# A change to a kernel

A Trainium2 kernel in Tile for eight cores. Each change is traced through the code before it is run; then its result is given, and at the end why.

## The inputs

From the reference program:

~~~python
kernel_name = 'mk_adaln_d1_jaxref_r4_ba4b26'
~~~

The reference program's inputs, by name, type and shape, before any split over the cores:

~~~text
L0_attn_inputs: bfloat16 [8, 1024, 256]
L0_attn_w_in: bfloat16 [768, 256]
L0_attn_w_out: bfloat16 [256, 256]
L0_attn_b_out: bfloat16 [256]
L0_ffn_W_r: bfloat16 [256, 256]
L0_ffn_W_k: bfloat16 [256, 256]
L0_ffn_W_v: bfloat16 [256, 256]
L0_ffn_mu_r: bfloat16 [256]
L0_ffn_mu_k: bfloat16 [256]
L0_c: bfloat16 [8, 256]
L0_wmod: bfloat16 [256, 1536]
~~~

## The kernel

This version passes the check below. Parts that the changes do not touch are left out, as marked.

~~~python
import concourse.bass as bass
import concourse.tile as tile
from concourse import mybir
from concourse.libnrt import ArmIdentity, get_dma_mask_from_physical, logical_to_physical_core_id
BF = mybir.dt.bfloat16
F32 = mybir.dt.float32
ALU = mybir.AluOpType
ACT = mybir.ActivationFunctionType
AX = ("core_a", "core_b", "hbm")
NB = 8
H, HD = 16, 16
EPS = 1e-5
def input_shard_spec():
    return {"L0_attn_inputs": (AX, None, None), "L0_c": (AX, None)}
def _target(arm):
    base = arm.logical - arm.logical % 8
    phys = logical_to_physical_core_id(base)
    return phys, ArmIdentity(phys, n=128).pa
def kernel(tc, ins, outs):
    nc = tc.nc
    x_d, w_in_d, w_out_d, b_out_d = (ins[k] for k in ("L0_attn_inputs", "L0_attn_w_in", "L0_attn_w_out", "L0_attn_b_out"))
    wr_d, wk_d, wv_d = ins["L0_ffn_W_r"], ins["L0_ffn_W_k"], ins["L0_ffn_W_v"]
    mur_d, muk_d, c_d, wmod_d = ins["L0_ffn_mu_r"], ins["L0_ffn_mu_k"], ins["L0_c"], ins["L0_wmod"]
    out_d = outs[0]
    RING = 2
    DVE_RATE, PE_RATE = 0.9, 0.32
    ACCS = 1
    LAG = 4
    import contextlib
    with contextlib.ExitStack() as st:
        cst = st.enter_context(tc.sbuf_pool(name="cst", bufs=1))
        wk = st.enter_context(tc.sbuf_pool(name="wk", bufs=8))
        pp = st.enter_context(tc.sbuf_pool(name="pp", bufs=LAG + 4))
        ps_s = st.enter_context(tc.psum_pool(name="ps_s", bufs=RING))
        ps_a = st.enter_context(tc.psum_pool(name="ps_a", bufs=ACCS))
        ps_m = st.enter_context(tc.psum_pool(name="ps_m", bufs=8 - ACCS - 2 * RING))
        st.enter_context(tc.manual_schedule())
        xs = cst.tile([128, NB, 256], BF, name="xs")
        xv = x_d[0, :, :].rearrange("(b p) d -> p b d", p=128)
        win = cst.tile([128, 6, 256], BF, name="win")
        wiv = w_in_d[:, :].rearrange("(k p) d -> p k d", p=128)
        wmod = cst.tile([128, 2, 1536], BF, name="wmod")
        wmv = wmod_d[:, :].rearrange("(k p) e -> p k e", p=128)
        ccol = cst.tile([128, 2], BF, name="ccol")
        bcol = cst.tile([128, 2], BF, name="bcol")
        mur = cst.tile([128, 2], BF, name="mur")
        muk = cst.tile([128, 2], BF, name="muk")
        wout = cst.tile([128, 2, 256], BF, name="wout")
        wr = cst.tile([128, 2, 256], BF, name="wr")
        wkk = cst.tile([128, 2, 256], BF, name="wkk")
        wv = cst.tile([128, 2, 256], BF, name="wv")
# ... lines 52 to 63 left out
        onesb = cst.tile([128, 512], BF, name="onesb")
        nc.vector.memset(onesb[:], 1.0)
        ident = cst.tile([128, 128], BF, name="ident")
        nc.gpsimd.affine_select(out=ident[:], in_=onesb[:, 0:128], compare_op=ALU.is_equal, fill=0.0, base=0,
                                pattern=[[-1, 128]], channel_multiplier=1)
        neghalf = cst.tile([128, 4], F32, name="neghalf")
        nc.gpsimd.memset(neghalf[:], -0.5)
        hm8 = cst.tile([128, 8], F32, name="hm8")
# ... lines 72 to 76 left out
        hm = cst.tile([128, 4], F32, name="hm")
        nc.vector.tensor_tensor(out=hm[:], in0=hm8[:, 0:4], in1=hm8[:, 4:8], op=ALU.add)
        KT = cst.tile([128, 2, 1024], BF, name="KT")
        QM = cst.tile([128, 2, 2, 4, 128], BF, name="QM")
        QM8 = cst.tile([128, NB - 2, 2, 8, 128], BF, name="QM8")
        V = cst.tile([128, NB, H, HD + 1], BF, name="V")
        h2T = cst.tile([128, 2, 1026], BF, name="h2T")
        xb = cst.tile([128, NB, 256], BF, name="xb")
        y = cst.tile([128, NB, 256], BF, name="y")
        rec = cst.tile([128, NB, H], F32, name="rec")
        recv = cst.tile([128, 8, NB, 256], BF, name="recv")
        flag = cst.tile([1, 16], F32, name="flag")
        flags = cst.tile([1, 8, 16], F32, name="flags")
        flagi = cst.tile([1, 1], mybir.dt.int32, name="flagi")
        def warm(out, n):
            nc.tensor.matmul(out, lhsT=onesb[:, 0:128], rhs=onesb[:, 0:n], start=True, stop=True, skip_group_check=True)
        wu = ps_s.tile([128, 512], F32, name="wu", tag="S")
        for _ in range(6):
            warm(wu[:], 512)
        sil = cst.tile([128, 2, 2], BF, name="sil")
        def mod_col(out, m):
            for k in range(2):
                for s in range(2):
                    nc.tensor.matmul(out, lhsT=wmod[:, k, m * 128:(m + 1) * 128], rhs=sil[:, k, s:s + 1],
                                     start=(k + s == 0), stop=(k + s == 2))
        modT = cst.tile([128, 12], F32, name="modT")
        winT = cst.tile([128, 2, 768], BF, name="winT")
        def ln_stats(src, name):
            st6 = wk.tile([128, 6], F32, name=name + "st", tag=name + "st")
            nc.vector.bn_stats(out=st6[:], in_=src)
            mv = wk.tile([128, 2], F32, name=name + "mv", tag=name + "mv")
            nc.vector.bn_aggr(out=mv[:], in_=st6[:])
            ve = wk.tile([128, 1], F32, name=name + "ve", tag=name + "ve")
            nc.vector.tensor_scalar(out=ve[:], in0=mv[:, 1:2], scalar1=EPS, scalar2=None, op0=ALU.add)
            rs = wk.tile([128, 1], F32, name=name + "rs", tag=name + "rs")
            nc.gpsimd.tensor_tensor(out=rs[:], in0=ve[:], in1=neghalf[:, 0:1], op=ALU.pow)
            return mv[:, 0:1], rs[:]
        mv1 = cst.tile([128, NB, 2], F32, name="mv1")
        ve1 = cst.tile([128, NB], F32, name="ve1")
        rs1 = cst.tile([128, NB], F32, name="rs1")
        def ln1_moments(i):
            st6 = wk.tile([128, 6], F32, name="l1st", tag="l1st")
            nc.vector.bn_stats(out=st6[:], in_=xs[:, i, :])
            nc.vector.bn_aggr(out=mv1[:, i, :], in_=st6[:])
        def ln1_rstd(lo, hi):
            nc.vector.tensor_scalar(out=ve1[:, lo:hi], in0=mv1[:, lo:hi, 1], scalar1=EPS, scalar2=None, op0=ALU.add)
            nc.gpsimd.tensor_tensor(out=rs1[:, lo:hi], in0=ve1[:, lo:hi], in1=neghalf[:, 0:hi - lo], op=ALU.pow)
        def ln_apply(src, mv, rs, name):
            xn = wk.tile([128, 256], BF, name=name + "xn", tag=name + "xn")
            nc.vector.tensor_scalar(out=xn[:], in0=src, scalar1=mv, scalar2=rs, op0=ALU.subtract, op1=ALU.mult)
            return xn
        def to_T(xn, dst, sc, bi, name, act=False):
            pts = [ps_m.tile([128, 2, 128], BF, name=name, tag="m") for _ in range(2 if act else 1)] * (1 if act else 2)
            for k in range(2):
                nc.tensor.transpose(pts[k][:, k, :], xn[:, k * 128:(k + 1) * 128], ident[:])
            for k in range(2):
                if act and k == 0:
                    nc.scalar.activation(out=dst(k), in_=pts[k][:, k, :], func=ACT.Identity, scale=sc[:, k:k + 1], bias=bi[:, k:k + 1])
                else:
                    nc.vector.tensor_scalar(out=dst(k), in0=pts[k][:, k, :], scalar1=sc[:, k:k + 1], scalar2=bi[:, k:k + 1],
                                            op0=ALU.mult, op1=ALU.add)
        def prep(b, early=False):
            xn = []
            for i in (b, b + 1):
                xn.append(ln_apply(xs[:, i, :], mv1[:, i, 0:1], rs1[:, i:i + 1], "l1"))
                if not early and i == b:
                    yield 1, 0.26, 0
            yield 2, 0.64, 0.26
            hT = wk.tile([128, 2, 2, 128], BF, name="hT", tag="hT")
            pts = [ps_m.tile([128, 2, 2, 128], BF, name="phT", tag="m") for _ in range(2 if early else 1)] * (1 if early else 2)
            for k in range(2):
                for i in range(2):
                    nc.tensor.transpose(pts[k][:, k, i, :], xn[i][:, k * 128:(k + 1) * 128], ident[:])
            for k in range(2):
                sc, bi = modT[:, 2 + k:3 + k], modT[:, k:k + 1]
                if early and k == 0:
                    nc.scalar.activation(out=hT[:, k], in_=pts[k][:, k], func=ACT.Identity, scale=sc, bias=bi)
                else:
                    nc.vector.tensor_scalar(out=hT[:, k], in0=pts[k][:, k], scalar1=sc, scalar2=bi, op0=ALU.mult, op1=ALU.add)
            if early:
                yield
            else:
                yield 2, 0, 0.26
            tok = slice(b * 128, (b + 2) * 128)
            qk = []
            for s in range(2):
                pk = ps_m.tile([128, 2, 256], F32, name="pqk", tag="m")
                qk.append(pk)
                for g in range(2):
                    if not early and s + g:
                        yield 1, 0.6 * g, 0.26
                    for k in range(2):
                        nc.tensor.matmul(pk[:, g, :], lhsT=winT[:, k, s * 256 + g * 128:s * 256 + (g + 1) * 128],
                                         rhs=hT[:, k].rearrange("p b q -> p (b q)"), start=(k == 0), stop=(k == 1))
                if s == 0:
                    qT = wk.tile([128, 2, 256], BF, name="qT", tag="qT")
                    nc.vector.tensor_copy(out=qT[:], in_=pk[:])
                elif early:
                    nc.scalar.activation(out=KT[:, :, tok], in_=pk[:], func=ACT.Copy)
                else:
                    nc.vector.tensor_copy(out=KT[:, :, tok], in_=pk[:])
            q4 = qT[:].rearrange("p g (b q) -> p b g q", b=2)
            if early:
                nc.scalar.activation(out=QM[:, b:b + 2, :, 3, :], in_=q4, func=ACT.Copy, scale=hm[:, 3:4])
                for e in range(3):
                    nc.vector.tensor_scalar(out=QM[:, b:b + 2, :, e, :], in0=q4, scalar1=hm[:, e:e + 1], scalar2=None, op0=ALU.mult)
            else:
                for e in range(8):
                    if e % 2 == 0:
                        yield 1, 0.52, 0
                    nc.vector.tensor_scalar(out=QM8[:, b - 2:b, :, e, :], in0=q4, scalar1=hm8[:, e:e + 1], scalar2=None, op0=ALU.mult)
            yield 1, 0, 0.26
            pv = ps_m.tile([128, 2, 256], F32, name="pv", tag="m")
            for i in range(2):
                for k in range(2):
                    nc.tensor.matmul(pv[:, i, :], lhsT=hT[:, k, i, :], rhs=winT[:, k, 512:768], start=(k == 0), stop=(k == 1))
                if i == 0 and not early:
                    yield 1, 0.6, 0.26
            nc.vector.tensor_copy(out=V[:, b:b + 2, :, 0:HD], in_=pv[:].rearrange("p b (h d) -> p b h d", h=H))
        def ln1_late():
            for i in range(4, NB):
                ln1_moments(i)
                yield 1, 0.45, 0
            ln1_rstd(4, NB)
            yield 3, 0, 0
        W = {}
        gates = cst.tile([128, 4], F32, name="gates")
        mus = cst.tile([128, 8], F32, name="mus")
        bbc = cst.tile([128, 256], BF, name="bbc")
        def weights2():
            pm = ps_m.tile([128, 8], F32, name="pmod", tag="m")
# ... lines 208 to 215 left out
            for o, m, f in ((0, 4, 1.0), (2, 10, 0.5)):
                sg = cst.tile([128, 2], F32, name=f"sg{o}")
                nc.vector.tensor_scalar(out=sg[:], in0=modT[:, m:m + 2], scalar1=0.0, scalar2=2.0 * f, op0=ALU.is_ge, op1=ALU.mult)
                ab = cst.tile([128, 2], F32, name=f"ab{o}")
# ... lines 220 to 229 left out
            bg = cst.tile([128, 2], F32, name="bg")
            nc.vector.tensor_tensor(out=bg[:], in0=bcol[:], in1=gates[:, 0:2], op=ALU.mult)
            bls = []
            for k in range(2):
                bl = cst.tile([128, 128], BF, name=f"bl{k}")
# ... lines 235 to 237 left out
            pb = ps_m.tile([128, 256], F32, name="pb", tag="m")
# ... lines 239 to 242 left out
            def tr(src, name):
                pt = ps_m.tile([128, 2, 256], BF, name=name, tag="m")
                for k in range(2):
                    for e in range(2):
                        nc.tensor.transpose(pt[:, k, e * 128:(e + 1) * 128], src[:, e, k * 128:(k + 1) * 128], ident[:])
                return pt
            for src, o, name in ((wout, 0, "woT"), (wv, 2, "wvT")):
                g = cst.tile([128, 2, 256], BF, name=name + "g")
                for e in range(2):
                    nc.vector.tensor_scalar(out=g[:, e, :], in0=src[:, e, :], scalar1=gates[:, o + e:o + e + 1], scalar2=None, op0=ALU.mult)
                yield 1, 0.33, 0.26
                pt = tr(g, name + "p")
                t = cst.tile([128, 2, 256], BF, name=name)
                nc.vector.tensor_copy(out=t[:], in_=pt[:])
                W[name] = t
                yield 1, 0.4, 0
            for src, o, name in ((wkk, 4, "wkT"), (wr, 0, "wrT")):
                pt = tr(src, name + "p")
                W[name] = [cst.tile([128, 2, 256], BF, name=f"{name}{s}") for s in range(2)]
                for s in range(2):
                    for k in range(2):
                        nc.vector.tensor_scalar(out=W[name][s][:, k, :], in0=pt[:, k, :], scalar1=mus[:, o + 2 * s + k:o + 2 * s + k + 1], scalar2=None, op0=ALU.mult)
                yield 1, 1.03, 0.26
        A = {}
        def normalise(i, acc):
            nc.vector.reciprocal(out=rec[:, i, :], in_=acc[:, :, HD])
            A[i] = wk.tile([128, H, HD], BF, name="A", tag="A")
            nc.vector.tensor_tensor(out=A[i][:], in0=acc[:, :, 0:HD], in1=rec[:, i, :].unsqueeze(2).to_broadcast([128, H, HD]), op=ALU.mult)
        def post(i, tail=False):
            gap = 2 if i < 6 else 1
            pt = ps_m.tile([128, 2, 128], BF, name="paT", tag="m")
            Af = A[i][:].rearrange("p h d -> p (h d)")
            for k in range(2):
                nc.tensor.transpose(pt[:, k, :], Af[:, k * 128:(k + 1) * 128], ident[:])
            aT = wk.tile([128, 2, 128], BF, name="aT", tag="aT")
            nc.vector.tensor_copy(out=aT[:], in_=pt[:])
            for b in ([0, 1] if i == 0 else [i + 1] if i + 1 < NB else []):
                nc.gpsimd.tensor_tensor(out=xb[:, b, :], in0=xs[:, b, :], in1=bbc[:], op=ALU.add)
            yield gap, 0.34, 0.26
            po = ps_m.tile([128, 256], F32, name="po", tag="m")
            for k in range(2):
                nc.tensor.matmul(po[:], lhsT=aT[:, k, :], rhs=W["woT"][:, k, :], start=(k == 0), stop=(k == 1))
            x1 = wk.tile([128, 256], BF, name="x1", tag="x1")
            nc.vector.tensor_tensor(out=x1[:], in0=po[:], in1=xb[:, i, :], op=ALU.add)
            if not tail:
                yield 1, 0.5, 0
            stats = ln_stats(x1[:], "l2")
            yield 2, 0.26, 0
            xn = ln_apply(x1[:], *stats, "l2")
            yield gap, 0.5, 0.13
            o = 2 + i * 128
            to_T(xn, lambda k: h2T[:, k, o:o + 128], modT[:, 8:10], modT[:, 6:8], "ph2T", act=tail)
            pk = ps_m.tile([128, 2, 128], F32, name="pfk", tag="m")
            kr = wk.tile([128, 2, 128], BF, name="kr", tag="kr")
            k2 = wk.tile([128, 2, 128], BF, name="k2", tag="k2")
            for d in range(2):
                yield 1 if d else gap, 0.34 * d, 0.26
                n = 0
                for s in range(2):
                    for k in range(2):
                        nc.tensor.matmul(pk[:, d, :], lhsT=W["wkT"][s][:, k, d * 128:(d + 1) * 128], rhs=h2T[:, k, o - s:o - s + 128], start=(n == 0), stop=(n == 3))
                        n += 1
            nc.vector.tensor_scalar(out=kr[:], in0=pk[:], scalar1=0.0, scalar2=None, op0=ALU.max)
            nc.vector.tensor_tensor(out=k2[:], in0=kr[:], in1=kr[:], op=ALU.mult)
            pr = ps_m.tile([128, 256], F32, name="pfr", tag="m")
            n = 0
            for s in range(2):
                yield 1, 0, 0.26
                for k in range(2):
                    nc.tensor.matmul(pr[:], lhsT=h2T[:, k, o - s:o - s + 128], rhs=W["wrT"][s][:, k, :], start=(n == 0), stop=(n == 3))
                    n += 1
            t = wk.tile([128, 256], BF, name="t", tag="t")
            nc.scalar.activation(out=t[:], in_=pr[:], func=ACT.Tanh, scale=0.5)
            yield gap, 0.34, 0.26
            pv = ps_m.tile([128, 256], F32, name="pfv", tag="m")
            for d in range(2):
                nc.tensor.matmul(pv[:], lhsT=k2[:, d, :], rhs=W["wvT"][:, d, :], start=(d == 0), stop=(d == 1))
            u = wk.tile([128, 256], BF, name="u", tag="u")
            nc.vector.scalar_tensor_tensor(out=u[:], in0=t[:], scalar=1.0, in1=pv[:], op0=ALU.add, op1=ALU.mult)
            nc.vector.tensor_tensor(out=y[:, i, :], in0=x1[:], in1=u[:], op=ALU.add)
        ov = out_d[:, :, :].rearrange("r (b p) d -> p r b d", p=128)
        with tc.collective(replica_groups=[list(range(8))], shared_outs=[recv[:], flags[:]], sems=NB + 1) as cc:
            def send(i, cc=cc):
                for arm in tc.SwitchCoreId([mybir.EngineType.Pool, mybir.EngineType.SP], n=128):
                    phys, pa = _target(arm)
                    r = arm.logical % 8
                    if r:
                        cc.remote_dma(recv[:, r, i, :], y[:, i, :], remote_sem=cc.sems[i], pid=pa.pnc, routing_id=pa.rid,
                                      dma_engine_mask=get_dma_mask_from_physical(int(arm), phys))
                    else:
                        if i == 0:
                            cc.wait_entry_barrier(synchronizes=[recv[:]])
                        tot = 0
                        for q in range(int(arm) // 8 * 8, int(arm) // 8 * 8 + 8):
                            if q != int(arm):
                                tot += bin(get_dma_mask_from_physical(q, int(arm))).count("1")
                        cc.wait_inc(cc.sems[i], tot, acquire=[recv[:, 1:8, i, :]])
                        nc.sync.dma_start(out=ov[:, 0, i, :], in_=y[:, i, :])
                        nc.sync.dma_start(out=ov[:, 1:8, i, :], in_=recv[:, 1:8, i, :])
            ext = cst.tile([128, 4], F32, name="ext")
            def extremes(part):
                r = rec[:, 0:NB - 1, :] if part == 0 else rec[:, NB - 1, :]
                r = r.rearrange("p b h -> p (b h)") if part == 0 else r
                nc.vector.tensor_reduce(out=ext[:, part:part + 1], in_=r, op=ALU.max, axis=mybir.AxisListType.X)
                nc.vector.tensor_reduce(out=ext[:, 2 + part:3 + part], in_=r, op=ALU.min, axis=mybir.AxisListType.X)
            def tell():
                extremes(1)
                low = wk.tile([128, 2], F32, name="low", tag="low")
                nc.vector.tensor_scalar(out=low[:], in0=ext[:, 2:4], scalar1=1e-25, scalar2=None, op0=ALU.is_lt)
                bad = wk.tile([128, 2], BF, name="bad", tag="bad")
                nc.vector.scalar_tensor_tensor(out=bad[:], in0=ext[:, 0:2], scalar=1e25, in1=low[:], op0=ALU.is_gt, op1=ALU.add)
                yield 1, 0.1, 0.1
                pf = ps_m.tile([1, 16], F32, name="pflag", tag="m")
                for k in range(2):
                    nc.tensor.matmul(pf[:], lhsT=bad[:, k:k + 1], rhs=onesb[:, 0:16], start=(k == 0), stop=(k == 1))
                nc.vector.tensor_copy(out=flag[:], in_=pf[:])
                cc.remote_dma_broadcast_einops(flags[:], flag[:], remote_sem=cc.sems[NB], repeat="R p f -> S p R f")
            units = [(i, j, g) for i in range(NB) for j in [i] + list(range(i)) for g in range(2)]
            N = len(units)
            first_of = {i: min(n for n, x in enumerate(units) if x[0] == i) for i in range(NB)}
            last_of = {i: max(n for n, x in enumerate(units) if x[0] == i) for i in range(NB)}
            acc = {}
            pend = {}
            def scores(n, whole=False):
                i, j, g = units[n]
                S = ps_s.tile([128, 2, 4, 128], F32, name="S", tag="S")
                for t in range(2):
                    b = 64 * t
                    if i < 2:
                        nc.tensor.matmul(S[:, t], lhsT=KT[b:b + 64, g, j * 128:(j + 1) * 128], rhs=QM[b:b + 64, i, g],
                                         start=True, stop=True, tile_position=(b, 0))
                    elif whole:
                        nc.tensor.matmul(S[:, t], lhsT=KT[:, g, j * 128:(j + 1) * 128], rhs=QM8[:, i - 2, g, 4 * t:4 * t + 4],
                                         start=True, stop=True)
                    else:
                        nc.tensor.matmul(S[:, t], lhsT=KT[b:b + 64, g, j * 128:(j + 1) * 128], rhs=QM8[b:b + 64, i - 2, g, 4 * t:4 * t + 4],
                                         start=True, stop=True, tile_position=(b, 0))
                P = pp.tile([128, 8, 128], BF, name="P", tag="P")
                nc.scalar.activation(out=P[:], in_=S[:].rearrange("p t e q -> p (t e) q"), func=ACT.Exp)
                if j == i:
                    nc.gpsimd.affine_select(out=P[:], in_=P[:], compare_op=ALU.is_ge, fill=0.0, base=0,
                                            pattern=[[0, 8], [1, 128]], channel_multiplier=-1)
                pend[n] = P
            def values(n):
                i, j, g = units[n]
                P = pend.pop(n)
                if n == first_of[i]:
                    acc[i] = ps_a.tile([128, H, HD + 1], F32, name="acc", tag="acc")
                for e in range(8):
                    h = g * 8 + e
                    nc.tensor.matmul(acc[i][:, h, :], lhsT=P[:, e, :], rhs=V[:, j, h, :],
                                     start=(n == first_of[i] and e == 0), stop=(n == last_of[i] and e == 7), skip_group_check=True)
                if n == last_of[i]:
                    normalise(i, acc.pop(i))
# ... lines 397 to 399 left out
            th = cst.tile([128, 2], F32, name="th")
            nc.scalar.activation(out=th[:], in_=ccol[:], func=ACT.Tanh, scale=0.5)
            ch = cst.tile([128, 2], F32, name="ch")
            nc.vector.tensor_scalar(out=ch[:], in0=ccol[:], scalar1=0.5, scalar2=None, op0=ALU.mult)
            silf = cst.tile([128, 2], F32, name="silf")
# ... lines 405 to 409 left out
            pT = ps_s.tile([128, 4, 256], BF, name="pwT", tag="S")
# ... lines 411 to 413 left out
            nc.scalar.activation(out=winT[:, :, 0:256].rearrange("p k (e f) -> p e k f", e=2),
                                 in_=pT[:, 0:2, :].rearrange("p e (k f) -> p e k f", k=2), func=ACT.Copy)
            wu = ps_s.tile([128, 512], F32, name="wu", tag="S")
            p01 = prep(0, True)
            next(p01)
            nc.vector.tensor_copy(out=winT[:, :, 256:512].rearrange("p k (e f) -> p e k f", e=2),
                                  in_=pT[:, 2:4, :].rearrange("p e (k f) -> p e k f", k=2))
            pm = ps_m.tile([128, 4], F32, name="pmod", tag="m")
            for m in range(4):
                mod_col(pm[:, m:m + 1], m)
            nc.vector.tensor_copy(out=modT[:, 0:2], in_=pm[:, 0:2])
            nc.vector.tensor_scalar(out=modT[:, 2:4], in0=pm[:, 2:4], scalar1=1.0, scalar2=None, op0=ALU.add)
            next(p01)
            ln1_moments(2)
            ln1_moments(3)
            ln1_rstd(2, 4)
            next(p01)
            pT2 = ps_m.tile([128, 2, 256], BF, name="pwT2", tag="m")
            for e in range(2):
                for k in range(2):
                    nc.tensor.transpose(pT2[:, e, k * 128:(k + 1) * 128], win[:, 4 + e, k * 128:(k + 1) * 128], ident[:])
            scores(0)
            scores(1)
            nc.vector.tensor_copy(out=winT[:, :, 512:768].rearrange("p k (e f) -> p e k f", e=2),
                                  in_=pT2[:].rearrange("p e (k f) -> p e k f", k=2))
            p23 = prep(2)
            next(p23)
            next(p23)
            for _ in p01:
                pass
            class Side:
                def __init__(self, name, gen, at, dve=0.3, pe=0.0):
                    self.name, self.gen, self.at, self.dve, self.pe = name, gen, at, dve, pe
            side = []
            done = {"p0"}
            sends = []
            credit = [1.2, 0.6]
            pe_used = [0]
            todo, hold = [], [0]
            def advance(x, now):
                credit[0] -= x.dve
                credit[1] -= x.pe
                pe_used[0] += x.pe
                try:
                    w, x.dve, x.pe = next(x.gen)
                    x.at = now + w
                except StopIteration:
                    side.remove(x)
                    done.add(x.name)
                    if x.name[0] == "o":
                        sends.append((now + 3, int(x.name[1:])))
            def step(now):
                for x in list(side):
                    if x.at <= now and (x.name[0] != "o" or "w" in done) and (x.name[0] != "p" or x.name == "p2" or "l" in done) and (x.name == "p4" or credit[0] > 0 and (x.pe == 0 or credit[1] > 0)):
                        advance(x, now)
            def flush_sends(now):
                for x in list(sends):
                    if x[0] <= now:
                        send(x[1])
                        sends.remove(x)
            for name, gen, at in (("l", ln1_late(), 3), ("p4", prep(4), 8), ("w", weights2(), 8), ("p6", prep(6), 24)):
                side.append(Side(name, gen, at))
            n = 2
            while n < N + LAG:
                fast = n < 14 or n > 46
                credit[0] = min(credit[0] + (1.3 if fast else DVE_RATE), 1.3)
                credit[1] = min(credit[1] + (0.6 if fast else PE_RATE), 0.6)
                for _ in range({2: 1, 3: 2, 4: 3, 5: 3, 6: 2, 7: 2}.get(n, 0)):
                    next(p23, None)
                if n < N:
                    i = units[n][0]
                    while i > 3 and f"p{i // 2 * 2}" not in done:
                        advance([x for x in side if x.name == f"p{i // 2 * 2}"][0], n)
                if n >= LAG:
                    todo.append(n - LAG)
                if n == N - 6:
                    extremes(0)
                if n == N + LAG - 1:
# ... lines 492 to 494 left out
                else:
                    for _ in range(2 if n < N else 9):
                        if not todo or hold[0] > 0:
                            break
                        m = todo.pop(0)
                        values(m)
                        if m == last_of[units[m][0]]:
                            credit[0] -= 0.5
                            if units[m][0] == NB - 1:
                                side.append(Side("t", tell(), n, 0.2, 0.13))
                            side.append(Side(f"o{units[m][0]}", post(units[m][0], units[m][0] == NB - 1), n + 1, 0.2, 0.13))
                            hold[0] = 1
                pe_used[0] = 0
                step(n)
                if n < N:
                    scores(n, pe_used[0] < 0.2)
                flush_sends(n)
                n += 1
            while side or sends:
                credit[:] = 9.0, 9.0
                step(n)
                flush_sends(n)
                n += 1
            cc.wait_inc(cc.sems[NB], 16, acquire=[flags[:]])
        worst = wk.tile([1, 1], F32, name="worst", tag="worst")
        nc.vector.tensor_reduce(out=worst[:], in_=flags[:].rearrange("p r f -> p (r f)"), op=ALU.max, axis=mybir.AxisListType.X)
        nc.vector.tensor_copy(out=flagi[:], in_=worst[:])
        unsafe = nc.values_load(flagi[:], min_val=0, max_val=4096)
        with tc.If(unsafe != 0):
            later = cst.tile([128, 128], BF, name="later")
# ... lines 525 to 527 left out
            own = cst.tile([128, H], BF, name="own")
            nc.vector.tensor_tensor(out=own[:], in0=ident[:, 0:H], in1=ident[:, H:2 * H], op=ALU.add)
            nm = cst.tile([128, 128], BF, name="nm")
            nc.vector.memset(nm[:], 0.0)
            Q01 = cst.tile([128, 2, 2, 8, 128], BF, name="Q01")
# ... lines 533 to 536 left out
            with tc.collective(replica_groups=[list(range(8))], shared_outs=[recv[:]], sems=NB) as cc2:
                for i in range(NB):
                    q8 = Q01[:, i] if i < 2 else QM8[:, i - 2]
                    negm = wk.tile([128, H], F32, name="negm", tag="negm")
                    n_keys = (i + 1) * 128
                    for h in range(H):
                        S = ps_s.tile([128, 1024], F32, name="Sq", tag="S")
# ... lines 544 to 550 left out
                    pt = ps_m.tile([128, 128], BF, name="pnm", tag="m")
                    nc.tensor.transpose(pt[:], nm[:], ident[:])
                    nmT = wk.tile([128, 128], BF, name="nmT", tag="nmT", bufs=1)
                    nc.vector.tensor_copy(out=nmT[:], in_=pt[:])
                    nmx = wk.tile([128, H, 128], BF, name="nmx", tag="nmx", bufs=1)
                    nc.vector.tensor_tensor(out=nmx[:], in0=nmT[:].unsqueeze(1).to_broadcast([128, H, 128]),
                                            in1=own[:].unsqueeze(2).to_broadcast([128, H, 128]), op=ALU.mult)
                    a = ps_a.tile([128, H, HD + 1], F32, name="acc", tag="acc")
                    mine = [n for n, x in enumerate(units) if x[0] == i]
                    for n in mine:
                        _, j, g = units[n]
                        S = ps_s.tile([128, 2, 4, 128], F32, name="S", tag="S")
# ... lines 563 to 565 left out
                        P = pp.tile([128, 8, 128], BF, name="P", tag="P")
# ... lines 567 to 581 left out
~~~

## The check

Each version is built for the chip and then run in the instruction-level simulator with its race detector on. The run must end, and the outputs must be finite and agree with the reference within bounds. A version can fail by a data race, a semaphore race, a deadlock, NaN or inf, wrong values, a read of memory that it has not written, or a refusal by the build. The simulator fills memory that was never written with NaN and refuses most reads of bytes that still belong to an earlier tile. Tile gives a tile its slot at its first write; tiles of one tag take their slots in the order in which the code first writes them, while other ready work may be reordered; a deadlock over slots is found when the kernel is built.

## Change 1, to the kernel above

~~~diff
--- before.py
+++ after.py
@@ -29,7 +29,7 @@
     import contextlib
     with contextlib.ExitStack() as st:
         cst = st.enter_context(tc.sbuf_pool(name="cst", bufs=1))
-        wk = st.enter_context(tc.sbuf_pool(name="wk", bufs=8))
+        wk = st.enter_context(tc.sbuf_pool(name="wk", bufs=5))
         pp = st.enter_context(tc.sbuf_pool(name="pp", bufs=LAG + 4))
         ps_s = st.enter_context(tc.psum_pool(name="ps_s", bufs=RING))
         ps_a = st.enter_context(tc.psum_pool(name="ps_a", bufs=ACCS))
@@ -168,18 +168,24 @@
                     for k in range(2):
                         nc.tensor.matmul(pk[:, g, :], lhsT=winT[:, k, s * 256 + g * 128:s * 256 + (g + 1) * 128],
                                          rhs=hT[:, k].rearrange("p b q -> p (b q)"), start=(k == 0), stop=(k == 1))
-                if s == 0:
+                if s == 0 and early:
+                    qT = wk.tile([128, 2, 256], BF, name="qT", tag="qT")
+                    nc.scalar.activation(out=qT[:], in_=pk[:], func=ACT.Copy)
+                elif s == 0:
                     qT = wk.tile([128, 2, 256], BF, name="qT", tag="qT")
                     nc.vector.tensor_copy(out=qT[:], in_=pk[:])
                 elif early:
-                    nc.scalar.activation(out=KT[:, :, tok], in_=pk[:], func=ACT.Copy)
+                    nc.vector.tensor_copy(out=KT[:, :, tok], in_=pk[:])
                 else:
                     nc.vector.tensor_copy(out=KT[:, :, tok], in_=pk[:])
             q4 = qT[:].rearrange("p g (b q) -> p b g q", b=2)
             if early:
-                nc.scalar.activation(out=QM[:, b:b + 2, :, 3, :], in_=q4, func=ACT.Copy, scale=hm[:, 3:4])
-                for e in range(3):
-                    nc.vector.tensor_scalar(out=QM[:, b:b + 2, :, e, :], in0=q4, scalar1=hm[:, e:e + 1], scalar2=None, op0=ALU.mult)
+                for i in range(2):
+                    nc.scalar.activation(out=QM[:, i, :, 3, :], in_=q4[:, i], func=ACT.Copy, scale=hm[:, 3:4])
+                    for e in range(3):
+                        nc.vector.tensor_scalar(out=QM[:, i, :, e, :], in0=q4[:, i], scalar1=hm[:, e:e + 1], scalar2=None, op0=ALU.mult)
+                    if i == 0:
+                        yield
             else:
                 for e in range(8):
                     if e % 2 == 0:
@@ -256,67 +262,126 @@
                 nc.vector.tensor_copy(out=t[:], in_=pt[:])
                 W[name] = t
                 yield 1, 0.4, 0
-            for src, o, name in ((wkk, 4, "wkT"), (wr, 0, "wrT")):
+            for src, name in ((wkk, "wkT"), (wr, "wrT")):
                 pt = tr(src, name + "p")
-                W[name] = [cst.tile([128, 2, 256], BF, name=f"{name}{s}") for s in range(2)]
-                for s in range(2):
+                W[name] = cst.tile([128, 2, 256], BF, name=name)
+                nc.vector.tensor_copy(out=W[name][:], in_=pt[:])
+                yield 0, 0.33, 0.26
+            for o, name in ((4, "wkT"), (0, "wrT")):
+                W[name + "s"] = [cst.tile([128, 2, 256], BF, name=f"{name}{q}") for q in range(2)]
+        def weights3():
+            for o, name in ((4, "wkT"), (0, "wrT")):
+                for q in range(2):
                     for k in range(2):
-                        nc.vector.tensor_scalar(out=W[name][s][:, k, :], in0=pt[:, k, :], scalar1=mus[:, o + 2 * s + k:o + 2 * s + k + 1], scalar2=None, op0=ALU.mult)
-                yield 1, 1.03, 0.26
+                        nc.gpsimd.tensor_scalar(out=W[name + "s"][q][:, k, :], in0=W[name][:, k, :], scalar1=mus[:, o + 2 * q + k:o + 2 * q + k + 1], scalar2=None, op0=ALU.mult)
+                        yield 1, 0, 0
         A = {}
-        def normalise(i, acc):
-            nc.vector.reciprocal(out=rec[:, i, :], in_=acc[:, :, HD])
-            A[i] = wk.tile([128, H, HD], BF, name="A", tag="A")
-            nc.vector.tensor_tensor(out=A[i][:], in0=acc[:, :, 0:HD], in1=rec[:, i, :].unsqueeze(2).to_broadcast([128, H, HD]), op=ALU.mult)
-        def post(i, tail=False):
-            gap = 2 if i < 6 else 1
+        def normalise(i, acc, h0=0, h1=H):
+            if i not in A:
+                A[i] = cst.tile([128, H, HD], BF, name=f"A{i}")
+            nc.vector.reciprocal(out=rec[:, i, h0:h1], in_=acc[:, :, HD])
+            nc.vector.tensor_tensor(out=A[i][:, h0:h1], in0=acc[:, :, 0:HD], in1=rec[:, i, h0:h1].unsqueeze(2).to_broadcast([128, h1 - h0, HD]), op=ALU.mult)
+        def next_xb(i):
+            for b in ([0, 1] if i == 0 else [i + 1] if i + 1 < NB else []):
+                nc.gpsimd.tensor_tensor(out=xb[:, b, :], in0=xs[:, b, :], in1=bbc[:], op=ALU.add)
+        def post(i):
             pt = ps_m.tile([128, 2, 128], BF, name="paT", tag="m")
             Af = A[i][:].rearrange("p h d -> p (h d)")
             for k in range(2):
                 nc.tensor.transpose(pt[:, k, :], Af[:, k * 128:(k + 1) * 128], ident[:])
             aT = wk.tile([128, 2, 128], BF, name="aT", tag="aT")
             nc.vector.tensor_copy(out=aT[:], in_=pt[:])
-            for b in ([0, 1] if i == 0 else [i + 1] if i + 1 < NB else []):
-                nc.gpsimd.tensor_tensor(out=xb[:, b, :], in0=xs[:, b, :], in1=bbc[:], op=ALU.add)
-            yield gap, 0.34, 0.26
+            next_xb(i)
+            yield 0, 0.9, 0.26
             po = ps_m.tile([128, 256], F32, name="po", tag="m")
             for k in range(2):
                 nc.tensor.matmul(po[:], lhsT=aT[:, k, :], rhs=W["woT"][:, k, :], start=(k == 0), stop=(k == 1))
             x1 = wk.tile([128, 256], BF, name="x1", tag="x1")
             nc.vector.tensor_tensor(out=x1[:], in0=po[:], in1=xb[:, i, :], op=ALU.add)
-            if not tail:
-                yield 1, 0.5, 0
             stats = ln_stats(x1[:], "l2")
             yield 2, 0.26, 0
             xn = ln_apply(x1[:], *stats, "l2")
-            yield gap, 0.5, 0.13
+            yield 0, 0.5, 0.13
             o = 2 + i * 128
-            to_T(xn, lambda k: h2T[:, k, o:o + 128], modT[:, 8:10], modT[:, 6:8], "ph2T", act=tail)
+            to_T(xn, lambda k: h2T[:, k, o:o + 128], modT[:, 8:10], modT[:, 6:8], "ph2T")
+            now, prev = h2T[:, :, o:o + 128], h2T[:, :, o - 1:o + 127]
+            d = wk.tile([128, 2, 128], BF, name="d", tag="d")
+            nc.gpsimd.tensor_tensor(out=d[:], in0=now, in1=prev, op=ALU.subtract)
+            yield 2, 0.8, 0
+            xk = wk.tile([128, 2, 128], BF, name="xk", tag="xk")
+            xr = wk.tile([128, 2, 128], BF, name="xr", tag="xr")
+            for t, c in ((xk, 4), (xr, 0)):
+                for k in range(2):
+                    nc.vector.scalar_tensor_tensor(out=t[:, k, :], in0=d[:, k, :], scalar=mus[:, c + k:c + k + 1], in1=prev[:, k, :], op0=ALU.mult, op1=ALU.add)
+            yield 0, 0.55, 0.26
             pk = ps_m.tile([128, 2, 128], F32, name="pfk", tag="m")
+            for e in range(2):
+                for k in range(2):
+                    nc.tensor.matmul(pk[:, e, :], lhsT=W["wkT"][:, k, e * 128:(e + 1) * 128], rhs=xk[:, k, :], start=(k == 0), stop=(k == 1))
             kr = wk.tile([128, 2, 128], BF, name="kr", tag="kr")
             k2 = wk.tile([128, 2, 128], BF, name="k2", tag="k2")
-            for d in range(2):
-                yield 1 if d else gap, 0.34 * d, 0.26
-                n = 0
-                for s in range(2):
-                    for k in range(2):
-                        nc.tensor.matmul(pk[:, d, :], lhsT=W["wkT"][s][:, k, d * 128:(d + 1) * 128], rhs=h2T[:, k, o - s:o - s + 128], start=(n == 0), stop=(n == 3))
-                        n += 1
             nc.vector.tensor_scalar(out=kr[:], in0=pk[:], scalar1=0.0, scalar2=None, op0=ALU.max)
             nc.vector.tensor_tensor(out=k2[:], in0=kr[:], in1=kr[:], op=ALU.mult)
+            yield 0, 0, 0.26
+            pr = ps_m.tile([128, 256], F32, name="pfr", tag="m")
+            for k in range(2):
+                nc.tensor.matmul(pr[:], lhsT=xr[:, k, :], rhs=W["wrT"][:, k, :], start=(k == 0), stop=(k == 1))
+            t = wk.tile([128, 256], BF, name="t", tag="t")
+            nc.scalar.activation(out=t[:], in_=pr[:], func=ACT.Tanh, scale=0.5)
+            tanhs[0] += 1
+            yield 0, 0.34, 0.26
+            pv = ps_m.tile([128, 256], F32, name="pfv", tag="m")
+            for e in range(2):
+                nc.tensor.matmul(pv[:], lhsT=k2[:, e, :], rhs=W["wvT"][:, e, :], start=(e == 0), stop=(e == 1))
+            u = wk.tile([128, 256], BF, name="u", tag="u")
+            nc.vector.scalar_tensor_tensor(out=u[:], in0=t[:], scalar=1.0, in1=pv[:], op0=ALU.add, op1=ALU.mult)
+            nc.gpsimd.tensor_tensor(out=y[:, i, :], in0=x1[:], in1=u[:], op=ALU.add)
+        tanhs = [0]
+        aT7 = cst.tile([128, 2, 128], BF, name="aT7")
+        def turn7(k):
+            pt = ps_m.tile([128, 128], BF, name="paT", tag="m")
+            nc.tensor.transpose(pt[:], A[NB - 1][:].rearrange("p h d -> p (h d)")[:, k * 128:(k + 1) * 128], ident[:])
+            nc.vector.tensor_copy(out=aT7[:, k, :], in_=pt[:])
+        def last_post(tell):
+            i, o = NB - 1, 2 + (NB - 1) * 128
+            wu = ps_s.tile([128, 512], F32, name="wu", tag="S")
+            def hot(*ns):
+                for n in ns:
+                    warm(wu[:, 0:n], n)
+            hot(512, 256)
+            turn7(1)
+            tell()
+            hot(512)
+            po = ps_m.tile([128, 256], F32, name="po", tag="m")
+            for k in range(2):
+                nc.tensor.matmul(po[:], lhsT=aT7[:, k, :], rhs=W["woT"][:, k, :], start=(k == 0), stop=(k == 1))
+            x1 = wk.tile([128, 256], BF, name="x1", tag="x1")
+            nc.vector.tensor_tensor(out=x1[:], in0=po[:], in1=xb[:, i, :], op=ALU.add)
+            xn = ln_apply(x1[:], *ln_stats(x1[:], "l2"), "l2")
+            hot(512, 512, 512, 512, 512)
+            to_T(xn, lambda k: h2T[:, k, o:o + 128], modT[:, 8:10], modT[:, 6:8], "ph2T", act=True)
+            hot(512)
+            pks = [ps_m.tile([128, 128], F32, name="pfk", tag="m") for _ in range(2)]
+            kr = wk.tile([128, 2, 128], BF, name="kr", tag="kr")
+            k2 = wk.tile([128, 2, 128], BF, name="k2", tag="k2")
+            for e in range(2):
+                for n, (k, q) in enumerate(((0, 0), (0, 1), (1, 0), (1, 1)) if e else ((1, 0), (1, 1), (0, 0), (0, 1))):
+                    nc.tensor.matmul(pks[e][:], lhsT=W["wkTs"][q][:, k, e * 128:(e + 1) * 128], rhs=h2T[:, k, o - q:o - q + 128], start=(n == 0), stop=(n == 3))
+            nc.vector.tensor_scalar(out=kr[:, 0, :], in0=pks[0][:], scalar1=0.0, scalar2=None, op0=ALU.max)
+            nc.scalar.activation(out=kr[:, 1, :], in_=pks[1][:], func=ACT.Relu)
+            for e in range(2):
+                nc.vector.tensor_tensor(out=k2[:, e, :], in0=kr[:, e, :], in1=kr[:, e, :], op=ALU.mult)
             pr = ps_m.tile([128, 256], F32, name="pfr", tag="m")
             n = 0
-            for s in range(2):
-                yield 1, 0, 0.26
-                for k in range(2):
-                    nc.tensor.matmul(pr[:], lhsT=h2T[:, k, o - s:o - s + 128], rhs=W["wrT"][s][:, k, :], start=(n == 0), stop=(n == 3))
+            for q in range(2):
+                for k in range(2):
+                    nc.tensor.matmul(pr[:], lhsT=h2T[:, k, o - q:o - q + 128], rhs=W["wrTs"][q][:, k, :], start=(n == 0), stop=(n == 3))
                     n += 1
             t = wk.tile([128, 256], BF, name="t", tag="t")
             nc.scalar.activation(out=t[:], in_=pr[:], func=ACT.Tanh, scale=0.5)
-            yield gap, 0.34, 0.26
             pv = ps_m.tile([128, 256], F32, name="pfv", tag="m")
-            for d in range(2):
-                nc.tensor.matmul(pv[:], lhsT=k2[:, d, :], rhs=W["wvT"][:, d, :], start=(d == 0), stop=(d == 1))
+            for e in range(2):
+                nc.tensor.matmul(pv[:], lhsT=k2[:, e, :], rhs=W["wvT"][:, e, :], start=(e == 0), stop=(e == 1))
             u = wk.tile([128, 256], BF, name="u", tag="u")
             nc.vector.scalar_tensor_tensor(out=u[:], in0=t[:], scalar=1.0, in1=pv[:], op0=ALU.add, op1=ALU.mult)
             nc.vector.tensor_tensor(out=y[:, i, :], in0=x1[:], in1=u[:], op=ALU.add)
@@ -351,16 +416,18 @@
                 nc.vector.tensor_scalar(out=low[:], in0=ext[:, 2:4], scalar1=1e-25, scalar2=None, op0=ALU.is_lt)
                 bad = wk.tile([128, 2], BF, name="bad", tag="bad")
                 nc.vector.scalar_tensor_tensor(out=bad[:], in0=ext[:, 0:2], scalar=1e25, in1=low[:], op0=ALU.is_gt, op1=ALU.add)
-                yield 1, 0.1, 0.1
+                yield
                 pf = ps_m.tile([1, 16], F32, name="pflag", tag="m")
                 for k in range(2):
                     nc.tensor.matmul(pf[:], lhsT=bad[:, k:k + 1], rhs=onesb[:, 0:16], start=(k == 0), stop=(k == 1))
                 nc.vector.tensor_copy(out=flag[:], in_=pf[:])
                 cc.remote_dma_broadcast_einops(flags[:], flag[:], remote_sem=cc.sems[NB], repeat="R p f -> S p R f")
-            units = [(i, j, g) for i in range(NB) for j in [i] + list(range(i)) for g in range(2)]
+            units = [(i, j, g) for i in range(NB - 1) for j in [i] + list(range(i)) for g in range(2)]
+            units += [(NB - 1, j, g) for g in range(2) for j in [NB - 1] + list(range(NB - 1))]
             N = len(units)
-            first_of = {i: min(n for n, x in enumerate(units) if x[0] == i) for i in range(NB)}
-            last_of = {i: max(n for n, x in enumerate(units) if x[0] == i) for i in range(NB)}
+            run = [(i, g if i == NB - 1 else 0) for i, j, g in units]
+            starts = {n for n in range(N) if n == 0 or run[n - 1] != run[n]}
+            ends = {n for n in range(N) if n == N - 1 or run[n + 1] != run[n]}
             acc = {}
             pend = {}
             def scores(n, whole=False):
@@ -386,14 +453,15 @@
             def values(n):
                 i, j, g = units[n]
                 P = pend.pop(n)
-                if n == first_of[i]:
-                    acc[i] = ps_a.tile([128, H, HD + 1], F32, name="acc", tag="acc")
+                half = i == NB - 1
+                first, last = n in starts, n in ends
+                if first:
+                    acc[0] = ps_a.tile([128, 8 if half else H, HD + 1], F32, name="acc", tag="acc")
                 for e in range(8):
-                    h = g * 8 + e
-                    nc.tensor.matmul(acc[i][:, h, :], lhsT=P[:, e, :], rhs=V[:, j, h, :],
-                                     start=(n == first_of[i] and e == 0), stop=(n == last_of[i] and e == 7), skip_group_check=True)
-                if n == last_of[i]:
-                    normalise(i, acc.pop(i))
+                    nc.tensor.matmul(acc[0][:, e if half else g * 8 + e, :], lhsT=P[:, e, :], rhs=V[:, j, g * 8 + e, :],
+                                     start=(first and e == 0), stop=(last and e == 7), skip_group_check=True)
+                if last:
+                    normalise(i, acc[0], *((g * 8, g * 8 + 8) if half else ()))
             ln1_moments(0)
             ln1_moments(1)
             ln1_rstd(0, 2)
@@ -416,13 +484,13 @@
             wu = ps_s.tile([128, 512], F32, name="wu", tag="S")
             p01 = prep(0, True)
             next(p01)
-            nc.vector.tensor_copy(out=winT[:, :, 256:512].rearrange("p k (e f) -> p e k f", e=2),
-                                  in_=pT[:, 2:4, :].rearrange("p e (k f) -> p e k f", k=2))
             pm = ps_m.tile([128, 4], F32, name="pmod", tag="m")
             for m in range(4):
                 mod_col(pm[:, m:m + 1], m)
             nc.vector.tensor_copy(out=modT[:, 0:2], in_=pm[:, 0:2])
             nc.vector.tensor_scalar(out=modT[:, 2:4], in0=pm[:, 2:4], scalar1=1.0, scalar2=None, op0=ALU.add)
+            nc.vector.tensor_copy(out=winT[:, :, 256:512].rearrange("p k (e f) -> p e k f", e=2),
+                                  in_=pT[:, 2:4, :].rearrange("p e (k f) -> p e k f", k=2))
             next(p01)
             ln1_moments(2)
             ln1_moments(3)
@@ -432,28 +500,29 @@
             for e in range(2):
                 for k in range(2):
                     nc.tensor.transpose(pT2[:, e, k * 128:(k + 1) * 128], win[:, 4 + e, k * 128:(k + 1) * 128], ident[:])
+            nc.scalar.activation(out=winT[:, :, 512:768].rearrange("p k (e f) -> p e k f", e=2),
+                                 in_=pT2[:].rearrange("p e (k f) -> p e k f", k=2), func=ACT.Copy)
             scores(0)
             scores(1)
-            nc.vector.tensor_copy(out=winT[:, :, 512:768].rearrange("p k (e f) -> p e k f", e=2),
-                                  in_=pT2[:].rearrange("p e (k f) -> p e k f", k=2))
+            next(p01)
             p23 = prep(2)
             next(p23)
             next(p23)
             for _ in p01:
                 pass
+            EXP, S_ROW, S_ALL, PV, HOP = 0.904, 0.39, 0.55, 0.2, 0.2
             class Side:
-                def __init__(self, name, gen, at, dve=0.3, pe=0.0):
-                    self.name, self.gen, self.at, self.dve, self.pe = name, gen, at, dve, pe
-            side = []
-            done = {"p0"}
-            sends = []
-            credit = [1.2, 0.6]
-            pe_used = [0]
+                def __init__(self, name, gen, at, ready=0.0, dve=0.3, pe=0.0):
+                    self.name, self.gen, self.at, self.ready, self.dve, self.pe = name, gen, at, ready, dve, pe
+            done, sends, side = {"p2"}, [], []
             todo, hold = [], [0]
+            t_pe, t_dve, used = [0.5], [1.5], [0.0]
+            ends_at = {-1: 0.0, 0: EXP, 1: 2 * EXP}
             def advance(x, now):
-                credit[0] -= x.dve
-                credit[1] -= x.pe
-                pe_used[0] += x.pe
+                t_pe[0] = (max(t_pe[0], x.ready) if x.pe else t_pe[0]) + x.pe
+                used[0] += x.pe
+                t_dve[0] = max(t_dve[0], t_pe[0]) + x.dve
+                x.ready = t_dve[0] + HOP
                 try:
                     w, x.dve, x.pe = next(x.gen)
                     x.at = now + w
@@ -461,23 +530,30 @@
                     side.remove(x)
                     done.add(x.name)
                     if x.name[0] == "o":
-                        sends.append((now + 3, int(x.name[1:])))
+                        sends.append((now + 4, int(x.name[1:])))
+            def allowed(x, now):
+                if x.at > now or x.name[0] == "o" and "w" not in done or x.name[0] in "pw" and "l" not in done:
+                    return False
+                if x.pe == 0:
+                    return t_dve[0] <= t_pe[0] + 0.9
+                return t_dve[0] <= t_pe[0] + 1.5 and max(t_pe[0], x.ready) + x.pe + S_ROW <= ends_at[now - 1] - 0.05
             def step(now):
-                for x in list(side):
-                    if x.at <= now and (x.name[0] != "o" or "w" in done) and (x.name[0] != "p" or x.name == "p2" or "l" in done) and (x.name == "p4" or credit[0] > 0 and (x.pe == 0 or credit[1] > 0)):
-                        advance(x, now)
+                again = True
+                while again:
+                    again = False
+                    for x in list(side):
+                        if allowed(x, now):
+                            advance(x, now)
+                            again = True
             def flush_sends(now):
                 for x in list(sends):
                     if x[0] <= now:
                         send(x[1])
                         sends.remove(x)
-            for name, gen, at in (("l", ln1_late(), 3), ("p4", prep(4), 8), ("w", weights2(), 8), ("p6", prep(6), 24)):
+            for name, gen, at in (("l", ln1_late(), 7), ("p4", prep(4), 8), ("w", weights2(), 14), ("p6", prep(6), 24), ("v", weights3(), 54)):
                 side.append(Side(name, gen, at))
             n = 2
             while n < N + LAG:
-                fast = n < 14 or n > 46
-                credit[0] = min(credit[0] + (1.3 if fast else DVE_RATE), 1.3)
-                credit[1] = min(credit[1] + (0.6 if fast else PE_RATE), 0.6)
                 for _ in range({2: 1, 3: 2, 4: 3, 5: 3, 6: 2, 7: 2}.get(n, 0)):
                     next(p23, None)
                 if n < N:
@@ -488,7 +564,7 @@
                     todo.append(n - LAG)
                 if n == N - 6:
                     extremes(0)
-                if n == N + LAG - 1:
+                if n == N:
                     hold[0] = 0
                 if hold[0] > 0:
                     hold[0] -= 1
@@ -498,23 +574,31 @@
                             break
                         m = todo.pop(0)
                         values(m)
-                        if m == last_of[units[m][0]]:
-                            credit[0] -= 0.5
-                            if units[m][0] == NB - 1:
-                                side.append(Side("t", tell(), n, 0.2, 0.13))
-                            side.append(Side(f"o{units[m][0]}", post(units[m][0], units[m][0] == NB - 1), n + 1, 0.2, 0.13))
+                        t_pe[0] += PV
+                        if m in ends and m < N - 1:
+                            t_dve[0] = max(t_dve[0], t_pe[0]) + 0.7
+                            i, g = run[m]
+                            if i < NB - 1:
+                                side.append(Side(f"o{i}", post(i), n, t_dve[0] + HOP, 0.2, 0.13))
                             hold[0] = 1
-                pe_used[0] = 0
-                step(n)
+                if n == N - 2:
+                    turn7(0)
+                used[0] = tanhs[0] = 0
                 if n < N:
-                    scores(n, pe_used[0] < 0.2)
+                    step(n)
+                    whole = used[0] < 0.2 and t_pe[0] + S_ALL <= ends_at[n - 1]
+                    scores(n, whole)
+                    t_pe[0] = max(t_pe[0], ends_at[n - 2]) + (S_ALL if whole else S_ROW)
+                    ends_at[n] = max(ends_at[n - 1], t_pe[0] + 0.05) + EXP + 0.264 * tanhs[0]
                 flush_sends(n)
                 n += 1
-            while side or sends:
-                credit[:] = 9.0, 9.0
-                step(n)
-                flush_sends(n)
-                n += 1
+            while side:
+                advance(side[0], n)
+            flush_sends(n + 9)
+            teller = tell()
+            next(teller)
+            last_post(lambda: next(teller, None))
+            send(NB - 1)
             cc.wait_inc(cc.sems[NB], 16, acquire=[flags[:]])
         worst = wk.tile([1, 1], F32, name="worst", tag="worst")
         nc.vector.tensor_reduce(out=worst[:], in_=flags[:].rearrange("p r f -> p (r f)"), op=ALU.max, axis=mybir.AxisListType.X)
~~~

### Trace

1. The hunks, in the diff's order.
- `wk` goes from 8 to 5 buffers for each tag that sets no `bufs=` of its own.
- `prep`, early path: `qT` is evacuated by ScalarE and `KT` by VectorE. `QM` is built one block at a time, with a new bare `yield` after block 0.
- `weights2`: `wkT` and `wrT` are now plain transposes. The mu-scaled copies `wkTs`, `wrTs` are filled by a new generator `weights3` on GpSimd.
- `normalise`: `A[i]` is a `cst` tile for each block and takes a head range. `post` mixes activations (`d`, `xk`, `xr`), and `y` is written by GpSimd. New: `turn7`, `last_post`, `aT7`, `tanhs`.
- `tell`: bare `yield`. `units`: block 7 is ordered by `g` first. `starts`/`ends` replace `first_of`/`last_of`.
- `values`: one accumulator, eight heads wide for block 7.
- Prologue: the `winT` copies move, with one more `next(p01)`.
- Scheduler: a time model replaces credits. The tail drains the sides, then calls `last_post` and `send(NB - 1)`.

2. Early `prep` by its yields. `next` 1 stops at `yield 2, 0.64, 0.26`, after `ln_apply`. `next` 2 emits the transposes and `hT`, which read `modT[:, 0:4]`; both `modT` writes stand above that call. `next` 3 reads `winT[..., 0:512]`; its second half is copied from `pT` just before `next` 2. It writes `qT`, `KT` and `QM[:, 0]`, then yields.

3. Does any score read `QM[:, 1]` too early? `scores(0)` and `scores(1)` are units (0,0,0) and (0,0,1), both i = 0, so they read `QM[b:b + 64, 0, g]`. The added `next(p01)` writes block 1 before `scores(2)`, unit (1,1,0). `q4[:, i]` is [128, 2, 128], as is `QM[:, i, :, e, :]`. `winT[..., 512:768]` is written from `pT2` before `for _ in p01` emits the `pv` matmuls. Order holds.

4. `ps_s` slots. The tiles are the first `wu`, `pT`, the second `wu` (no printed line writes it, so it takes no slot), then S0 and S1. `pT`'s last reader, the moved `winT` copy, still stands before `scores(0)`. With two slots, S0 follows `wu` and S1 follows `pT`. No cycle.

5. `prep(2)` has 12 yields. Two are taken in the prologue, then 1, 2, 3, 3 at n = 2..5, and at n = 6 the twelfth yield and the end. Block 2's first unit is 2 + 4 = 6, and `scores(6)` comes after those calls in the same trip. `done = {"p2"}` agrees.

6. Can `p4` be forced before LN1's late moments exist? Side `l` now starts at 7 instead of 3. Model by hand: before the step at n = 7, `t_pe` is 5.47 and `t_dve` 4.16, so 4.16 <= 5.47 + 0.9 and `l` advances, giving `t_dve` 5.77. Later trips add 0.45 each while `t_pe` gains about 0.9. The moments come at 7, 8, 9, 10, `ln1_rstd` at 11, and the end at 14. Forcing begins with i = 4, at unit 2 + 4 + 6 + 8 = 20. There is slack of several trips, and `allowed` keeps `p` and `w` behind `l` otherwise.

7. Deadlock over `ps_m` (8 - 1 - 4 = 3 slots)? Tiles held over a yield are `pqk` at g = 1 and `pv` at i = 0, one for each `prep`. `p4` is finished by force at 20 and `p6` starts at 24. In `post`, every PSUM tile (`paT`, `po`, `ph2T`, `pfk`, `pfr`, `pfv`) is read before its next yield. Posts wait for `w`, so at most one held tile plus one transient coexist then. What `weights2` holds over its unseen yields lies in left-out lines.

8. Can posts overtake each other? `post(i)` reads `prev = h2T[:, :, o - 1:o + 127]`, whose first column comes from `post(i - 1)`. `step` walks `side` in order, so o(i-1) is tested directly before o(i). At an equal stage its `at` and `ready` are no later, because `t_dve` only grows, and `dve`, `pe` are equal. If the earlier one is refused, so is the later one. The to_T stage therefore keeps block order. Column 1 for i = 0 was also read by the old code through `o - s`; its writer is in left-out lines.

9. Five `wk` buffers: the longest life in a post is `x1`, from the second stage of a post to its end. Six posts would need to be open together. Post 5 enters only when unit 41 is consumed, about n = 46, and `w` opens at 14. Posts 0 to 3 queue unstarted until `w` ends, and list order serves the oldest first. A post charges about 3.5 µs of modelled VectorE time against 0.9 µs a trip, so an `x1` backlog of six needs `w` to end very late. `weights2` is partly left out, so its exact end cannot be counted. `l1xn` needs 2 for each `prep`, and `A` no longer uses this pool.

10. Mixing algebra. The old matmuls used weights scaled by `mus[o + k]` on the current row and `mus[o + 2 + k]` on the previous one. The new form is mu·(now − prev) + prev, equal if the second is 1 − mu, the usual token shift; the lines writing `mus` are left out. The extra bf16 rounding of `d` and `xk` is of the same order as rounding scaled weights.

11. Operand legality. GpSimd's new work (`d`, `y`, `wkTs`, `wrTs`) touches only SBUF, which matters because PSUM is closed to it (the Trainium skill, "PSUM — Partial Sum Buffer"). The odd start `o - 1` is a multiple of two bytes, which satisfies element alignment for bf16 (the Trainium skill, "SBUF — State Buffer"). ScalarE reads PSUM for `qT` and `kr`, which is allowed.

12. Accumulator. For block 7, units 56..63 are g = 0 and 64..71 g = 1, so `starts` holds 56 and 64, `ends` 63 and 71. `start` is set only on e = 0, which clears the bank's bits; the other heads overwrite their own columns and later units add, as "PSUM — Partial Sum Buffer" states. The second tile's first write waits for `normalise`'s reads. 8 × 17 × 4 = 544 bytes, one bank.

13. Is `A[7]` there for `turn7(0)` at n = 70? Unit 63 enters `todo` at 67. The last hold, after unit 55 near 59, is long caught up at two a trip. It is consumed by 68 at the latest, writing heads 0..7, which are columns 0..127. At n = 72 `hold` is cleared, and trips up to 75 drain all units, so `turn7(1)` sees heads 8..15. `extremes(0)` at 66 needs `rec` rows 0..6, the last from unit 55.

14. Tail. `while side: advance(side[0], n)` finishes the posts and `weights3`. The latter starts at 54 without testing `w`, but reads `W["wkTs"]`, which `w` sets; posts of seven blocks depend on `w` having ended, and it has 40 trips. Sends stamped n + 4 are flushed at n + 9. `xb` row 7 is written by `post(6)` through `next_xb`. `tell` broadcasts after those sends, and `send(NB - 1)` follows the `y` write. Each block uses its own `cc.sems[i]` once.

15. `last_post` in `ps_m`: `paT`, `pflag`, `po`, two `ph2T`, two `pfk`, `pfr`, `pfv`, each read before a fourth live tile is needed. Its `wu` follows consumed S tiles and is never read. `tanhs` is bound before any generator runs.

16. Weighing: no printed line gives a fault. The riskiest new access is `prev` in `post`, closed by the in-order test `for x in list(side)`. Residual risks are the `x1` slots, the left-out fallback lines using changed helpers, and `mus`. A pass is forecast.

Verdict before the run: it passes the check (chance of passing: 82 in 100).

### Result

The version deadlocked.

~~~text
concourse.bass_interp.DeadlockException: Deadlock detected!
Tile x1_1332 (needed by I-1333, InstTensorTensor from kernel.py::300) is waiting for a slot of tag 'x1' (without tag= or offset=, a tile's tag is its name) of pool 'wk' (bufs=5); all of that tag's slots are held by x1_1019, x1_1047, x1_1073, x1_1099, x1_1125.
Tile pfr_1399 (needed by I-1400, InstMatmult from kernel.py::328) is waiting for a slot of tag 'm' of pool 'ps_m' (bufs=3); all of that tag's slots are held by pfk_1355, pfk_1364, po_1329.
If the tiles on a line above must be live at the same time, raise bufs= for their tag or give some of them another tag.
Core 0, ins I-1335, InstBNStats from kernel.py::106 deadlocked waiting for instruction I-1333, InstTensorTensor from kernel.py::300 to complete in instruction I-1335
Core 0, ins I-1337, InstBNStatsAggregate from kernel.py::108 deadlocked waiting for instruction I-1335, InstBNStats from kernel.py::106 to complete in instruction I-1337
Core 0, ins I-1339, InstTensorScalarPtr from kernel.py::110 deadlocked waiting for instruction I-1337, InstBNStatsAggregate from kernel.py::108 to complete in instruction I-1339
Core 0, ins I-1341, InstTensorTensor from kernel.py::112 deadlocked waiting for instruction I-1339, InstTensorScalarPtr from kernel.py::110 to complete in instruction I-1341
Core 0, ins I-1362, InstTensorScalarPtr from kernel.py::323 deadlocked waiting for instruction I-1339, InstTensorScalarPtr from kernel.py::110 to start in instruction I-1362
Core 0, ins I-1363, InstTensorTensor from kernel.py::324 deadlocked waiting for instruction I-1362, InstTensorScalarPtr from kernel.py::323 to complete in instruction I-1363
Core 0, ins I-1371, InstTensorScalarPtr from kernel.py::323 deadlocked waiting for instruction I-1363, InstTensorTensor from kernel.py::324 to start in instruction I-1371
[cut]
~~~

## Trying a fix

Step 9 stated the condition for this fault, six posts open together, and discounted it. Line 300 is the `x1` add in `post`. By block order `x1_1332` belongs to post 5, and the five holders to posts 0 to 4. Each `x1` lives until its post's last line, the GpSimd write of `y`. `pfk_1355` and `pfr_1399`, code of earlier posts, follow I-1333 in program order, so no holder had ended. VectorE stalls at I-1333, the `kr` read I-1362 stands behind it, and the `pfk` slots stay held: the second slot line is a consequence. The cut from `bufs=8` to 5 set it off. A repair must cover every open post. Seven posts and `last_post` make eight `x1` tiles, so only that tag needs eight; other post tags live one or two stages, and block order bounds them.

~~~diff
--- before.py
+++ after.py
@@ -297,5 +297,5 @@
             for k in range(2):
                 nc.tensor.matmul(po[:], lhsT=aT[:, k, :], rhs=W["woT"][:, k, :], start=(k == 0), stop=(k == 1))
-            x1 = wk.tile([128, 256], BF, name="x1", tag="x1")
+            x1 = wk.tile([128, 256], BF, name="x1", tag="x1", bufs=8)
             nc.vector.tensor_tensor(out=x1[:], in0=po[:], in1=xb[:, i, :], op=ALU.add)
             stats = ln_stats(x1[:], "l2")
@@ -356,5 +356,5 @@
             for k in range(2):
                 nc.tensor.matmul(po[:], lhsT=aT7[:, k, :], rhs=W["woT"][:, k, :], start=(k == 0), stop=(k == 1))
-            x1 = wk.tile([128, 256], BF, name="x1", tag="x1")
+            x1 = wk.tile([128, 256], BF, name="x1", tag="x1", bufs=8)
             nc.vector.tensor_tensor(out=x1[:], in0=po[:], in1=xb[:, i, :], op=ALU.add)
             xn = ln_apply(x1[:], *ln_stats(x1[:], "l2"), "l2")
~~~

Eight slots give every `x1` of the seven posts and `last_post` its own, so I-1333 can no longer wait for one; the `pfk` and `po` tiles are then read and free `pfr_1399`. The cost is three more slots of 512 bytes per partition. The emission order does not depend on slots, so `xr` and `k2` with five should hold, because earlier posts reach their reads first. A second fault, in the tail, the remote sends or the left-out lines, could still show. A pass is likely. Chance of passing: 84 in 100.

The patched version passed the check.

The run confirms that `x1` slots were the fault and that nothing else fails the check; the patched version was not run on a chip. The patch cures the fault and adds no order, giving up 1,536 bytes per partition. Eight is the count of `x1` tiles in the seven posts and `last_post`; "only that tag needs eight" is not shown, since six or seven were not tried. A cap on how many posts may be open would be another repair. The message does not number the posts: that the waiting tile is post 5's and the holders are those of posts 0 to 4 is inferred. "block order bounds them" is wrong as an argument: block order fixes which post reaches a stage first, not how many posts hold `xr` or `k2` at once. That five slots are enough for those tags is shown by the run alone.

## Why change 1 failed

The rule comes from the message: a tag has at most as many live tiles as the `bufs=` for that tag, and one more waits for a release. Under `tc.manual_schedule()` VectorE keeps the written order, so a release whose chain passes through later VectorE work cannot come. Before the change, `bufs=8` matched the eight posts, so `x1` could not run short; after it, nothing in `allowed` limits how many posts hold one.

On a chip. The build stops while the instructions are being ordered, so no program exists and nothing reaches a chip.

The trace in hindsight. Step 9 asked the right question and closed it on an estimate: an `x1` backlog of six "needs `w` to end very late", and "list order serves the oldest first". Neither is a bound.

List order fixes who is tested first, not how many are open. After an advance, `x.ready = t_dve[0] + HOP` makes the older post late for the test `max(t_pe[0], x.ready) + x.pe + S_ROW <= ends_at[now - 1] - 0.05`, and `yield 2, 0.26, 0` parks it for two trips with `x1` live. A younger post, still in an earlier stage with an old `ready`, can open its own `x1` meanwhile. Step 8's argument holds only for equal stages.

The check that was available: set `bufs=5` beside the seven posts that enter `side` and look in `allowed` for a cap on open posts; there is none. With eight slots for `x1`, as in the patched version, no estimate of the backlog is needed.

Step 7 considered `ps_m` alone, without a reader on VectorE stalled by another pool's slot. Step 16 ranked the slots only as a residual risk, and its "no printed line gives a fault" was false: `bufs=5` and the uncapped `allowed` are both printed.

To carry over. When a change cuts a pool's `bufs` while a scheduler interleaves generators, find the code that caps how many generators hold a tile across yields; oldest-first testing with per-item ready times is no such cap.
